# Bidirectional decayed attention, shared GEGLU network and top-two routed experts

A Trainium2 kernel in raw Bass, and a series of changes to it. Each change is traced through the code, then its result is given.

The first `nc.Block()` runs a software pipeline over `NG` groups of 1024 tokens: in each step `begin` starts a new group, while `end`, `ffn` and `tail` serve the groups one, two and three steps older. The tensor engine transposes the context, adds the scans in `sums` and runs the shared network in `upg`, `upa` and `down`; the scalar engine supplies exponentials and `gelu`; the vector engine runs the scans, routing, `geglu` and the residual sums. During some steps the sync engine loads expert weights into the two halves of `wst`, and the scalar and vector engines split each into `w1h` and `w1l`. The second block runs the routed experts on tiles of 256 sorted rows, and the third adds each token's two expert results to `acc` and stores it. Within a block, counting semaphores order the engines: each producer increments one and each consumer waits for a count computed from the group, expert or tile number.

## The inputs

The reference program's inputs, by name, type and shape:

~~~text
x: float32 [128, 64, 128]
ctx_1024: float32 [128, 64, 128]
L0_xattn_w: float32 [1, 1, 128]
L0_xattn_u: float32 [1, 1, 128]
L0_ffn_Ws1: float32 [128, 512]
L0_ffn_bs1: float32 [512]
L0_ffn_Ws2: float32 [256, 128]
L0_ffn_bs2: float32 [128]
L0_ffn_We1: float32 [12, 128, 768]
L0_ffn_be1: float32 [12, 768]
L0_ffn_We2: float32 [12, 384, 128]
L0_ffn_be2: float32 [12, 128]
L0_ffn_Wr: float32 [128, 12]
L0_ffn_br: float32 [12]
~~~

## The kernel

This version passes the check below. Parts that the changes do not touch are left out, as marked.

~~~python
from contextlib import ExitStack
import concourse.bass as bass
from concourse import mybir
ALU = mybir.AluOpType
ACT = mybir.ActivationFunctionType
AX = mybir.AxisListType
F32 = mybir.dt.float32
F16 = mybir.dt.float16
BF16 = mybir.dt.bfloat16
I32 = mybir.dt.int32
U32 = mybir.dt.uint32
PE = mybir.EngineType.PE
P = 128
EPS = 1e-5
TAU = 1.5
UP = 256.0
DOWN = 1.0 / UP
def xattn_ffn_kernel(nc, x, ctx_in, w, u, Ws1, bs1, Ws2, bs2, We1, be1, We2, be2, Wr, br, out):
    BATCH, T_LEN, C = x.shape
    E = Wr.shape[1]
    N = BATCH * T_LEN
    G = 1024
    J = G // P
    H = G // 2
    JH = H // P
    NG = N // G
    HS = Ws2.shape[0]
    HR = We2.shape[1]
    KS, KR = HS // P, HR // P
    S = 256
    NT = 2 * N // S + E - 1
    CAP = N + S
    ROW = P + 2
    W = 5
    PADROW = E * CAP
    NOWHERE = 1 << 20
# ... lines 37 to 40 left out
    sorted_d = nc.dram_tensor("sorted_rows", (E * CAP + S, ROW), F32, kind="Internal").ap()
    parts_d = nc.dram_tensor("bias_parts", (3, (E + 1) * C), BF16, kind="Internal").ap()
    y_d = nc.dram_tensor("expert_out", (2 * N, P), F32, kind="Internal").ap()
    yg_d = y_d.rearrange("(g j p k) c -> g p j (k c)", j=J, p=P, k=2)
    with ExitStack() as ctx:
        def sb(name, shape, dt):
            return ctx.enter_context(nc.sbuf_tensor(name, shape, dt))
        def ps(name, shape, dt):
            return ctx.enter_context(nc.psum_tensor(name, shape, dt))
        def sem(name):
            return ctx.enter_context(nc.semaphore(name))
# ... lines 52 to 63 left out
        NB = E * 2 * KR + 2 * KS + 2
        WROW, UROW = NB - 2, NB - 1
# ... lines 66 to 111 left out
        gl = sb("gl", [P, KS, H], F32)
        hid = sb("hid", [P, 2, KS, H], F32)
        wst = sb("wst", [P, 2, 2 * HR], F32)
        lg = sb("lg", [P, J, E], F32)
# ... lines 116 to 126 left out
        slot = sb("slot", [P, 2, J, 2], U32)
        hidw = hid[:, :, :, :].rearrange("p a k n -> p (a k n)")
        b2f = hidw[0:E + 1, 0:C]
        b2r = hidw[0:E + 1, C:2 * C]
# ... lines 131 to 141 left out
        fww = fw[:, :, :].rearrange("p a n -> p (a n)")
        tgl = fww[:, 0:KR * S].rearrange("p (k n) -> p k n", k=KR)
        nsigw = nsig[:, :, :, :].rearrange("p a j c -> p (a j c)")
        tyo = nsigw[:, 0:W * S].rearrange("p (s h c) -> p s h c", s=W, h=2)
        ekw = ek[:, :, :, :, :].rearrange("p a h v n -> p (a h v n)")
        thid = ekw[:, 0:W * KR * S].rearrange("p (s k n) -> p s k n", s=W, k=KR)
        ybuf = ekw.rearrange("p (s j k c) -> p s j k c", s=2, j=J, k=2)
        p_ct = ps("p_ct", [P, H], F32)
        p_num = ps("p_num", [P, H], F32)
        p_den = ps("p_den", [P, H], F32)
        p_xT = ps("p_xT", [P, 2, H], F16)
        p_rt = ps("p_rt", [P, 512], F32)
        p_g = ps("p_g", [P, H], F32)
        p_a = ps("p_a", [P, H], F32)
        p_y = ps("p_y", [P, H], F32)
        p_lg = p_rt[:, 0:J * E]
        p_pf = p_rt[:, 128:128 + J * E]
        p_cnt = p_rt[:, 256:256 + E]
        p_vec = p_rt[:, 384:384 + NB]
        p_tile = p_rt[0:1, 0:2 * P]
        p_tg = [p_ct, p_num, p_den]
        p_ta = [p_g, p_a, p_rt]
        p_tx = p_xT
        p_ty = p_y
        passed = sem("passed")
        x_in = [sem(f"x_in{b}") for b in range(3)]
        first_bn = sem("first_bn")
        first_mv = sem("first_mv")
        first_ln = sem("first_ln")
        first_guess = sem("first_guess")
        first_step = sem("first_step")
# ... lines 173 to 207 left out
        xTp_done = sem("xTp_done")
        xT_done = sem("xT_done")
        lgp_done = sem("lgp_done")
        rt_step = sem("rt_step")
# ... lines 212 to 246 left out
        SW_LOADS, POOL_CONSTS, DVE_CONSTS, META, TABS = 16 * 10, 18, 11, 4, 4
        LNS = 7
        def grp(i, c):
            return 2 * i + c
        def turn(i, c):
            return i + c // 2 + 1
        def steps(eng, body):
            for i in range(2):
                body(i, 0)
                body(i, 1)
            with eng.Fori(2, NG // 2) as i:
                body(i, 0)
                body(i, 1)
            body(NG // 2, 0)
            body(NG // 2, 1)
# ... lines 262 to 266 left out
        def experts(i, c):
            when = {0: (0, 1), 1: (2, 3), 2: (4, 5), 3: (6, 7), NG: (8, 9), NG + 1: (10, 11)}
            return when.get(grp(i, c), ()) if isinstance(i, int) else ()
        def ifat(eng, i, c, back, sm, value):
            if not isinstance(i, int) or grp(i, c) >= back:
                eng.wait_ge(sm, value)
        def alone(eng):
            eng.sem_inc(passed, 1)
        with nc.Block() as block:
            @block.sync
            def _(sp):
                def loads(i, c):
# ... lines 279 to 282 left out
                    sp.dma_start(ct[:, k, :, :], cg_d[g, :, :, :]).then_inc(ctx_ld[k], 16)
                def weights(i, c):
                    for e in experts(i, c):
                        if e >= 2:
                            sp.wait_ge(wlo_done, e - 1)
                        sp.dma_start(wst[:, e % 2, :], We1[e, :, :]).then_inc(w_ld[e % 2], 16)
                sp.dma_start(vrow[0:E * 2 * KR, :], be1.rearrange("e (k p) -> (e k) p", p=P)).then_inc(sw_in, 16)
                sp.dma_start(vrow[E * 2 * KR:WROW, :], bs1.rearrange("(k p) -> k p", p=P)).then_inc(sw_in, 16)
                sp.dma_start(vrow[WROW:UROW, :], w[0, :, :]).then_inc(sw_in, 16)
                sp.dma_start(vrow[UROW:NB, :], u[0, :, :]).then_inc(sw_in, 16)
# ... lines 293 to 331 left out
                def const(ins):
                    n[0] += 1
                    ins.then_inc(pool_const, 1)
                def behind(ins):
                    pool.wait_ge(pool_const, n[0])
                    const(ins())
# ... lines 338 to 437 left out
            def _(act):
# ... lines 439 to 446 left out
                def exps(i, c, h):
                    g = grp(i, c)
                    act.wait_ge(ctxT_done, 2 * g + h + 1)
                    ifat(act, i, c, 2, np_done, 2 * (g - 2) + h + 1)
                    nc.scalar.activation(ek[:, c % 2, h, 1, :], p_ct[:, :], ACT.Exp).then_inc(ek_done, 1)
# ... lines 452 to 459 left out
                def outx(i, c, h):
                    g = grp(i, c)
                    act.wait_ge(xTp_done, 2 * g + h + 1)
                    ifat(act, i, c, 1, upa_done, 4 * (g - 1) + 2 * h + 2)
                    ifat(act, i, c, 1, lgp_done, g)
                    nc.scalar.activation(xT[:, h, :, :], p_xT[:, :, :], ACT.Copy).then_inc(xT_done, 1)
                def gelu(i, c, h, f):
                    n = 4 * grp(i, c) + 2 * h + f
                    act.wait_ge(upg_done, n + 1)
                    if not (isinstance(i, int) and n <= 1):
                        act.wait_ge(hid_done, n - 1)
                    nc.scalar.activation(gl[:, f, :], (p_g, p_ct)[f][:, :], ACT.Gelu, scale=DOWN,
                                         bias=vcol[:, E * 2 * KR + KS + f:E * 2 * KR + KS + f + 1]).then_inc(gl_done, 1)
                def weigh(i, c):
                    g = grp(i, c)
                    act.wait_ge(diff_done, g + 1)
                    ifat(act, i, c, 1, meta_done, META * g)
                    nc.scalar.activation(ediff[:, :], diff[:, :], ACT.Exp, scale=1.0 / TAU).then_inc(ediff_done, 1)
                def firstguess(b):
# ... lines 479 to 482 left out
                def guess(i, c):
                    g = grp(i, c)
                    act.wait_ge(mv_done, g + 1)
                    ifat(act, i, c, 1, ln_step, LNS * g)
                    nc.scalar.activation(lnl[:, :], mv[:, :, 1], ACT.Ln, bias=epsc[:, 0:1]).then_inc(lnl_done, 1)
                    act.wait_ge(lnl_done, g + 1)
                    nc.scalar.activation(lng[:, :], lnl[:, :], ACT.Exp, scale=-0.5).then_inc(guess_done, 1)
                def weights(i, c):
                    for e in experts(i, c):
                        act.wait_ge(w_ld[e % 2], 16 * (e // 2 + 1))
                        nc.scalar.activation(w1h[:, e * 2 * HR:(e + 1) * 2 * HR], wst[:, e % 2, :], ACT.Copy,
                                             scale=UP).then_inc(whi_done, 1)
                def sigmoids(i, c):
                    k, g = c % 2, grp(i, c)
                    for b in range(3):
                        if isinstance(i, int) and g == batches[b][0]:
                            act.wait_ge(first_step, LNS * (b + 1))
                    ifat(act, i, c, 2, den_done, 2 * (g - 2) + 2)
                    alone(act)
                    for j in range(J):
# ... lines 503 to 506 left out
                def normed(i, c):
                    k, g = c % 2, grp(i, c)
                    act.wait_ge(ln_step, LNS * (g + 1))
                    ifat(act, i, c, 1, lo_done, g)
                    alone(act)
                    for j in range(J):
# ... lines 513 to 515 left out
                def high(i, c):
                    k, g = c % 2, grp(i, c)
                    act.wait_ge(xn_done, g + 1)
                    ifat(act, i, c, 2, xTp_done, 2 * (g - 2) + 2)
                    ifat(act, i, c, 2, scat[k], 16 * 2 * J * (turn(i, c) - 1))
                    alone(act)
                    nc.scalar.activation(rows[:, k, :, 0, 0:C // 2].bitcast(F16), xn[:, :, :],
                                         ACT.Copy).then_inc(hi_done, 1)
                def body(i, c):
                    begin, end, ffn, tail = stages(i, c)
                    if end:
                        reciprocal(i, c - 1, 1)
                    if begin:
                        exps(i, c, 0)
                    if ffn:
                        outx(i, c - 2, 0)
                        outx(i, c - 2, 1)
                    if begin:
                        exps(i, c, 1)
                    weights(i, c)
                    if end:
                        guess(i, c - 1)
                    if isinstance(i, int) and grp(i, c) == 0:
                        firstguess(0)
                    if begin:
                        sigmoids(i, c)
                    if end:
                        normed(i, c - 1)
                    if end:
                        high(i, c - 1)
                    if ffn:
                        weigh(i, c - 2)
                    if begin:
                        reciprocal(i, c, 0)
                    if isinstance(i, int) and grp(i, c) in (0, 1):
                        firstguess(grp(i, c) + 1)
                    if ffn:
                        nc.scalar.preload_act_table_set("gelu_and_others")
                        gelu(i, c - 2, 0, 0)
                        gelu(i, c - 2, 0, 1)
                        gelu(i, c - 2, 1, 0)
                        gelu(i, c - 2, 1, 1)
                        if end:
                            nc.scalar.preload_act_table_set("natural_log_exp_and_others")
                steps(act, body)
            @block.vector
            def _(dve):
                n = [0]
                def const(ins, wait=True):
                    n[0] += 1
                    ins.then_inc(dve_const, 1)
                    if wait:
                        dve.wait_ge(dve_const, n[0])
                dve.wait_ge(sw_in, SW_LOADS)
                dve.wait_ge(act_const, 4)
                dve.wait_ge(pool_const, POOL_CONSTS)
                const(nc.vector.tensor_copy(decay[:, :], ewu[:, 0:1].to_broadcast([P, 2 * H + 1])))
                const(nc.vector.memset(decay[:, 0:2 * H + 1:T_LEN], 0.0), False)
                const(nc.vector.tensor_scalar(diagu[:, :], identf[:, :], ewu[:, 1:2], None, ALU.mult), False)
                const(nc.vector.tensor_scalar(vup[:, :], vcol[:, :], UP, None, ALU.mult), False)
                const(nc.vector.scalar_tensor_tensor(s1l[:, :], s1f[:, :], UP, s1h[:, :], ALU.mult, ALU.subtract), False)
                const(nc.vector.scalar_tensor_tensor(wrl[:, :], wrf[:, :], UP, wrh[:, :], ALU.mult, ALU.subtract), False)
# ... lines 578 to 588 left out
                def scan(i, c, h):
                    g = grp(i, c)
                    dve.wait_ge(ekv_done, 2 * g + h + 1)
                    ifat(dve, i, c, 1, np_done, 2 * (g - 1) + h + 1)
                    src = ek[:, c % 2, h, :, :].rearrange("p v n -> p (v n)")
                    nc.vector.tensor_tensor_scan(fw[:, h, 1:2 * H + 1], decay[:, 0:2 * H], src, 0.0,
# ... lines 595 to 602 left out
                def back(a):
                    p, (_, m) = a.ap[0], a.ap[-1]
                    return bass.AP(a.tensor, a.offset + m - 1, [list(p), [-1, m]])
                def den(i, c, h):
                    k, g = c % 2, grp(i, c)
                    dve.wait_ge(dp_done, 2 * g + h + 1)
                    dve.wait_ge(nsig_done, g + 1)
                    if not (isinstance(i, int) and g == 0 and h == 0):
                        dve.wait_ge(x2_done, 2 * g + h)
                    nc.vector.scalar_tensor_tensor(dens[:, :], nsig[:, k, h * JH:(h + 1) * JH, :].rearrange("p j c -> p (j c)"),
                                                   1.0, p_den[:, :], ALU.add, ALU.mult).then_inc(den_done, 1)
# ... lines 614 to 625 left out
                def add(i, c, h):
                    g = grp(i, c)
                    n = 2 * g + h
                    dve.wait_ge(newton, 2 * n + 2)
                    at = acc[:, bass.ds(g * J + h * JH, JH), :].rearrange("p j c -> p (j c)")
                    nc.vector.tensor_tensor(at, at, rcp[:, :], ALU.subtract).then_inc(x2_done, 1)
                def geglu(i, c, h, f):
                    g = grp(i, c)
                    n = 4 * g + 2 * h + f
                    dve.wait_ge(upa_done, n + 1)
                    dve.wait_ge(gl_done, n + 1)
                    ifat(dve, i, c, 1, yp_done, 2 * (g - 1) + h + 1)
                    if isinstance(i, int) and n == 0:
                        dve.wait_ge(parts_out, 16)
                        dve.wait_ge(first_step, 3 * LNS)
                    nc.vector.scalar_tensor_tensor(hid[:, h, f, :], p_a[:, :], vup[:, E * 2 * KR + f:E * 2 * KR + f + 1],
                                                   gl[:, f, :], ALU.add, ALU.mult).then_inc(hid_done, 1)
                def addffn(i, c, h):
                    g = grp(i, c)
                    dve.wait_ge(yp_done, 2 * g + h + 1)
                    at = acc[:, bass.ds(g * J + h * JH, JH), :].rearrange("p j c -> p (j c)")
                    nc.vector.scalar_tensor_tensor(at, p_y[:, :], DOWN, at, ALU.mult, ALU.add).then_inc(acc_done, 1)
                def logits(i, c):
                    g = grp(i, c)
                    dve.wait_ge(lgp_done, g + 1)
                    ifat(dve, i, c, 1, rt_step, 5 * g)
                    ifat(dve, i, c, 1, tab_step, TABS * g)
                    ifat(dve, i, c, 1, meta_done, META * g)
                    nc.vector.scalar_tensor_tensor(lg[:, :, :], p_lg.rearrange("p (j e) -> p j e", e=E), DOWN,
                                                   brb[:, None, :].to_broadcast([P, J, E]), ALU.mult, ALU.add).then_inc(rt_step, 1)
                def best(i, c):
# ... lines 657 to 662 left out
                def which(i, c):
# ... lines 664 to 666 left out
                    for j in range(J):
                        ins = nc.vector.max_index(topi[:, j, :], top[:, j, :], lg[:, j, :])
                    ifat(dve, i, c, 1, ediff_done, g)
                    nc.vector.tensor_tensor(diff[:, :], top[:, :, 1], top[:, :, 0], ALU.subtract).then_inc(diff_done, 1)
                    ins.then_inc(rt_step, 1)
# ... lines 672 to 675 left out
                    dve.wait_ge(rt_step, 5 * g + 4)
                    ifat(dve, i, c, 1, pf_done, g)
                    nc.vector.tensor_tensor(both[:, :, :], oneh[:, :, 0, :], oneh[:, :, 1, :], ALU.add).then_inc(both_done, 1)
                def assign(i, c):
# ... lines 680 to 718 left out
                def stats(i, c):
# ... lines 720 to 731 left out
                    ins.then_inc(mv_done, 1)
                def weights(i, c):
                    for e in experts(i, c):
                        dve.wait_ge(whi_done, e + 1)
                        nc.vector.scalar_tensor_tensor(w1l[:, e * 2 * HR:(e + 1) * 2 * HR], wst[:, e % 2, :], UP,
                                                       w1h[:, e * 2 * HR:(e + 1) * 2 * HR],
                                                       ALU.mult, ALU.subtract).then_inc(wlo_done, 1)
# ... lines 739 to 742 left out
                def body(i, c):
                    begin, end, ffn, tail = stages(i, c)
                    s = grp(i, c)
                    if end:
                        quotient(i, c - 1, 1)
                    if begin:
                        ekv(i, c, 0)
                    if end:
# ... lines 751 to 753 left out
                    if end:
                        add(i, c - 1, 1)
                        stats(i, c - 1)
                    if begin:
                        scan(i, c, 0)
                    if ffn:
                        logits(i, c - 2)
                    if begin:
                        cutoff(i, c, 0)
                    if isinstance(i, int) and s == 0:
                        firststats(0)
                    if ffn:
                        best(i, c - 2)
                    if begin:
                        ekv(i, c, 1)
                    if ffn:
                        which(i, c - 2)
                    if begin:
                        scan(i, c, 1)
                    if ffn:
                        assign(i, c - 2)
                    if begin:
                        cutoff(i, c, 1)
                        den(i, c, 0)
                    if isinstance(i, int) and s in (0, 1):
                        firststats(s + 1)
                    if ffn:
                        weigh(i, c - 2)
                    if end:
                        second(i, c - 1)
                    if begin:
                        quotient(i, c, 0)
                        refine(i, c, 0)
                        add(i, c, 0)
                    if tail and not begin:
                        addffn(i, c - 3, 1)
                    if isinstance(i, int) and s == NG + 1:
                        table()
                    if not begin:
                        weights(i, c)
                    if ffn:
                        geglu(i, c - 2, 0, 0)
                    if tail and begin:
                        addffn(i, c - 3, 1)
                    if begin:
                        den(i, c, 1)
                        weights(i, c)
                    if ffn:
                        geglu(i, c - 2, 0, 1)
                    if ffn:
                        geglu(i, c - 2, 1, 0)
                        geglu(i, c - 2, 1, 1)
                def table():
                    n = [TABS * NG]
                    def link(ins):
                        n[0] += 1
                        ins.then_inc(tab_step, 1)
                        dve.wait_ge(tab_step, n[0])
                    def row(k):
                        return tab[:, k, :]
                    def col(k):
                        return tcol[:, k:k + 1]
                    dve.wait_ge(cnt_done, 1)
                    link(nc.vector.tensor_copy(counts[:, :], p_cnt))
                    nc.vector.tensor_tensor(padat[:, :], counts[0:1, :], ebase[0:1, :], ALU.add).then_inc(tab_done, 1)
                    link(nc.vector.tensor_scalar(tabi[:, 0, :], counts[:, :], float(S - 1), None, ALU.add))
                    link(nc.vector.tensor_scalar(tabi[:, 1, :], tabi[:, 0, :], S.bit_length() - 1, None,
                                                 ALU.logical_shift_right))
                    link(nc.vector.tensor_copy(row(0), tabi[:, 1, :]))
                    link(nc.vector.memset(row(2), 1.0))
                    link(nc.vector.tensor_tensor_scan(row(1), row(2), row(0), 0.0, ALU.mult, ALU.add))
                    link(nc.vector.tensor_tensor(row(3), row(1), row(0), ALU.subtract))
                    link(nc.vector.scalar_tensor_tensor(row(4), row(3), -float(S), ebase[:, :], ALU.mult, ALU.add))
                    link(nc.vector.tensor_scalar(row(5), row(1), tileno[:, 0:1], None, ALU.is_le))
                    link(nc.vector.tensor_reduce(col(2), row(5), AX.X, ALU.add))
                    link(nc.vector.tensor_scalar(row(2), eidx[:, :], col(2), None, ALU.is_equal))
                    link(nc.vector.tensor_tensor(row(3), row(2), row(4), ALU.mult))
                    link(nc.vector.tensor_reduce(col(3), row(3), AX.X, ALU.add))
                    link(nc.vector.scalar_tensor_tensor(col(4), tileno[:, :], float(S), col(3), ALU.mult, ALU.add))
                    link(nc.vector.tensor_scalar(col(5), tileno[:, :], -float(S), float(PADROW), ALU.mult, ALU.add))
                    link(nc.vector.tensor_scalar(col(0), col(2), float(E), None, ALU.is_ge))
                    link(nc.vector.scalar_tensor_tensor(col(1), col(5), col(0), col(4), ALU.mult, ALU.add))
                    nc.vector.tensor_scalar(col(0), col(2), float(E - 1), None, ALU.min).then_inc(tcol_done, 1)
                    dve.wait_ge(trow_done, 1)
                    for table_, a in ((tileE, 0), (tileR, P)):
                        nc.vector.tensor_copy(table_[:, :, 0:W], p_tile[:, a:a + NT].rearrange(
                            "p (r k) -> p r k", k=W)).then_inc(tab_done, 1)
                        nc.vector.tensor_copy(table_[:, 1:NT // W, W], p_tile[:, a + W - 1:a + NT - 1:W]).then_inc(tab_done, 1)
                    nc.vector.memset(tileE[:, 0, W:W + 1], 0).then_inc(tab_done, 1)
# ... lines 843 to 846 left out
            def _(pe):
# ... lines 848 to 852 left out
                def ctxT(i, c, h):
                    k, g = c % 2, grp(i, c)
                    if h == 0:
                        pe.wait_ge(ctx_ld[k], 16 * turn(i, c))
                    if not (isinstance(i, int) and g == 0 and h == 0):
                        pe.wait_ge(ekv_done, 2 * g + h)
                    if h == 0:
                        ifat(pe, i, c, 3, gl_done, 4 * (g - 2))
                    for j in range(JH):
                        ins = nc.tensor.transpose(p_ct[:, j * P:(j + 1) * P], ct[:, k, h * JH + j, :], identf[:, :])
                    ins.then_inc(ctxT_done, 1)
                def sums(i, c, h, v):
                    k, g = c % 2, grp(i, c)
                    n = 2 * g + h
                    bank, done, used = ((p_num, np_done, quo_done), (p_den, dp_done, den_done))[v]
                    pe.wait_ge(scan_done, n + 1)
                    if not (isinstance(i, int) and n == 0):
                        pe.wait_ge(used, n)
                    for j in range(JH):
                        to = bank[:, j * P:(j + 1) * P]
                        a = v * H + j * P
                        nc.tensor.matmul(to, fw[:, h, a:a + P], identf[:, :], start=True, stop=False)
                        nc.tensor.matmul(to, bw[:, h, a + 1:a + 1 + P], identf[:, :], start=False, stop=False)
                        ins = nc.tensor.matmul(to, ek[:, k, h, v, j * P:(j + 1) * P], diagu[:, :],
                                               start=False, stop=True)
                    ins.then_inc(done, 1)
                def turnx(i, c, h):
                    k, g = c % 2, grp(i, c)
                    pe.wait_ge(lo_done, g + 1)
                    if not (isinstance(i, int) and g == 0 and h == 0):
                        pe.wait_ge(xT_done, 2 * g + h)
                    for l in range(2):
                        for j in range(JH):
                            ins = nc.tensor.transpose(
                                p_xT[:, l, j * P:(j + 1) * P],
                                rows[:, k, h * JH + j, 0, l * (C // 2):(l + 1) * (C // 2)].bitcast(F16), identh[:, :])
                    ins.then_inc(xTp_done, 1)
                def router(i, c):
                    g = grp(i, c)
                    pe.wait_ge(xT_done, 2 * g + 2)
                    ifat(pe, i, c, 1, slot_done, g)
                    for j in range(J):
                        xh = xT[:, j // JH, 0, (j % JH) * P:(j % JH + 1) * P]
                        xl = xT[:, j // JH, 1, (j % JH) * P:(j % JH + 1) * P]
                        to = p_lg[:, j * E:(j + 1) * E]
                        nc.tensor.matmul(to, xh, wrh[:, :], start=True, stop=False)
                        nc.tensor.matmul(to, xh, wrl[:, :], start=False, stop=False)
                        ins = nc.tensor.matmul(to, xl, wrh[:, :], start=False, stop=True)
                    ins.then_inc(lgp_done, 1)
                def prefix(i, c):
                    g = grp(i, c)
                    pe.wait_ge(both_done, g + 1)
                    ifat(pe, i, c, 1, slot_done, g)
                    nc.tensor.matmul(p_pf, before[:, :], both[:, :, :].rearrange("p j e -> p (j e)"), start=True, stop=False)
                    for j in range(J - 1):
                        nc.tensor.matmul(p_pf[:, (j + 1) * E:J * E], ones[:, :],
                                         both[:, j:j + 1, :].to_broadcast([P, J - 1 - j, E]), start=False, stop=False)
                    nc.tensor.matmul(p_pf, ones[:, :], hist[:, None, :].to_broadcast([P, J, E]),
                                     start=False, stop=True).then_inc(pf_done, 1)
                def up(bank, off, i, c, h, f):
                    cols = slice(off + f * P, off + (f + 1) * P)
                    nc.tensor.matmul(bank[:, :], s1h[:, cols], xT[:, h, 0, :], start=True, stop=False)
                    nc.tensor.matmul(bank[:, :], s1h[:, cols], xT[:, h, 1, :], start=False, stop=False)
                    return nc.tensor.matmul(bank[:, :], s1l[:, cols], xT[:, h, 0, :], start=False, stop=True)
                def upg(i, c, h, f):
                    g = grp(i, c)
                    n = 4 * g + 2 * h + f
                    pe.wait_ge(xT_done, 2 * g + h + 1)
                    if f == 1 and h == 0:
                        pe.wait_ge(ekv_done, min(2 * (g + 2) + 2, 2 * NG) if isinstance(i, int) else 2 * (g + 2) + 2)
                    if not (isinstance(i, int) and n <= 1):
                        pe.wait_ge(gl_done, n - 1)
                    up((p_g, p_ct)[f], HS, i, c, h, f).then_inc(upg_done, 1)
                def upa(i, c, h, f):
                    g = grp(i, c)
                    n = 4 * g + 2 * h + f
                    pe.wait_ge(xT_done, 2 * g + h + 1)
                    if not (isinstance(i, int) and n == 0):
                        pe.wait_ge(hid_done, n)
                    up(p_a, 0, i, c, h, f).then_inc(upa_done, 1)
                def down(i, c, h):
                    g = grp(i, c)
                    pe.wait_ge(hid_done, 4 * g + 2 * h + 2)
                    if not (isinstance(i, int) and g == 0 and h == 0):
                        pe.wait_ge(acc_done, 2 * g + h)
                    for j in range(JH):
                        to = p_y[:, j * P:(j + 1) * P]
                        for f in range(KS):
                            nc.tensor.matmul(to, hid[:, h, f, j * P:(j + 1) * P], s2[:, f, :], start=(f == 0), stop=False)
                        ins = nc.tensor.matmul(to, ones[0:3, :], b2s[:, E * C:(E + 1) * C], start=False, stop=True)
                    ins.then_inc(yp_done, 1)
                def body(i, c):
                    begin, end, ffn, tail = stages(i, c)
                    if isinstance(i, int) and grp(i, c) == 3:
                        pe.wait_ge(parts_in, 16)
                    if begin:
                        ctxT(i, c, 0)
                    if ffn:
                        turnx(i, c - 2, 0)
                    if tail:
                        down(i, c - 3, 0)
                    if ffn:
                        turnx(i, c - 2, 1)
                    if begin:
                        ctxT(i, c, 1)
                    if ffn:
                        router(i, c - 2)
                        upg(i, c - 2, 0, 0)
                        upa(i, c - 2, 0, 0)
                    if tail:
                        down(i, c - 3, 1)
                    if begin:
                        sums(i, c, 0, 1)
                    if ffn:
                        prefix(i, c - 2)
                    if begin:
                        sums(i, c, 0, 0)
                    if ffn:
                        upg(i, c - 2, 0, 1)
                    if isinstance(i, int) and grp(i, c) == NG + 1:
                        table()
                    if begin:
                        sums(i, c, 1, 1)
                    if ffn:
                        upg(i, c - 2, 1, 0)
                    if begin:
                        sums(i, c, 1, 0)
                    if ffn:
                        upa(i, c - 2, 0, 1)
                        upg(i, c - 2, 1, 1)
                        upa(i, c - 2, 1, 0)
                        upa(i, c - 2, 1, 1)
                def table():
                    pe.wait_ge(tab_step, TABS * NG)
                    nc.tensor.matmul(p_cnt, ones[:, :], hist[:, :], start=True, stop=True).then_inc(cnt_done, 1)
                    pe.wait_ge(tcol_done, 1)
                    for k in range(2):
                        ins = nc.tensor.transpose(p_tile[:, k * P:(k + 1) * P], tcol[:, k:k + 1], identf[:, :])
                    ins.then_inc(trow_done, 1)
                steps(pe, body)
                for h in range(2):
                    down(NG // 2 - 1, 1, h)
        def tiles(eng, kind, table, low, high, body):
            def round_of(i, first, last):
                count = W + 1 if kind == PE else W
                entries = table[0:1, i, 0:count] if isinstance(i, int) else \
# ... lines 999 to 1011 left out
        with nc.Block() as block:
            @block.sync
            def _(sp):
                def body(i, c, row, first, last):
                    if not first:
                        sp.wait_ge(t_out[c], 32 * i)
                    sp.dma_start(tin[:, c, :, :], sorted_d[bass.ds(row[c], S), :].rearrange("(h p) r -> p h r", p=P)
                                 ).then_inc(t_in[c], 16)
                tiles(sp, mybir.EngineType.SP, tileR, 0, PADROW, body)
            @block.tensor
            def _(pe):
                def turnx(i, c):
                    t = W * i + c
                    pe.wait_ge(t_in[c % W], 16 * (i + c // W + 1))
                    if not (isinstance(i, int) and t == 0):
                        pe.wait_ge(tx_done, t)
                    for l in range(2):
# ... lines 1029 to 1032 left out
                    ins.then_inc(txp_done, 1)
                def up(i, c, k, e, first):
                    t = W * i + c
                    if k == 0:
                        pe.wait_ge(tx_done, t + 1)
                    if not (first and c == 0):
                        pe.wait_ge(thid_done, KR * (t - 1) + k + 1)
                    xh, xl = txT[:, c, 0, :], txT[:, c, 1, :]
                    for bank, off, done in ((p_tg[k], KR + k, tg_done), (p_ta[k], k, ta_done)):
                        to = bank[:, 0:S]
                        cols = bass.ds(e * (2 * HR) + off * P, P)
                        nc.tensor.matmul(to, w1h[:, cols], xh, start=True, stop=False)
                        nc.tensor.matmul(to, w1h[:, cols], xl, start=False, stop=False)
                        nc.tensor.matmul(to, w1l[:, cols], xh, start=False, stop=True).then_inc(done, 1)
                def down(i, c, e):
                    t = W * i + c
                    pe.wait_ge(thid_done, KR * t + KR)
                    if not (isinstance(i, int) and t == 0):
                        pe.wait_ge(ty_done, t)
                    for h in range(2):
                        to = p_ty[:, h * P:(h + 1) * P]
                        for k in range(KR):
                            nc.tensor.matmul(to, thid[:, c % W, k, h * P:(h + 1) * P],
                                             w2[:, bass.ds(e * KR + k, 1), :], start=(k == 0), stop=False)
                        ins = nc.tensor.matmul(to, ones[0:3, :], b2s[:, bass.ds(e * C, C)], start=False, stop=True)
                    ins.then_inc(typ_done, 1)
# ... lines 1059 to 1074 left out
            def _(act):
                def outx(i, c, first):
                    t = W * i + c
                    act.wait_ge(txp_done, t + 1)
                    if not (first and c < W):
                        act.wait_ge(ta_done, KR * (t - W) + KR)
                    nc.scalar.activation(txT[:, c % W, :, :], p_tx[:, 0, 0:2 * S].rearrange("p (l n) -> p l n", l=2),
                                         ACT.Copy).then_inc(tx_done, 1)
                def body(i, c, expert, first, last):
                    t, e = W * i + c, expert[c]
                    if first and c == 0:
                        outx(i, 0, first)
                        outx(i, 1, first)
                    for k in range(KR):
                        act.wait_ge(tg_done, KR * t + k + 1)
                        if not (first and c == 0):
                            act.wait_ge(thid_done, KR * (t - 1) + k + 1)
                        alone(act)
                        nc.scalar.activation(tgl[:, k, :], p_tg[k][:, 0:S], ACT.Gelu, scale=DOWN,
                                             bias=vcol[:, bass.ds(e * (2 * KR) + KR + k, 1)]).then_inc(tgl_done, 1)
                        if k == 1 and not (last and c + 2 >= W):
                            outx(i, c + 2, first)
                tiles(act, mybir.EngineType.Activation, tileE, 0, E - 1, body)
            @block.vector
            def _(dve):
                def outy(i, c, first):
                    t = W * i + c
                    dve.wait_ge(typ_done, t + 1)
                    if not (isinstance(i, int) and t < W):
                        dve.wait_ge(t_out[c % W], 32 * (i + c // W))
                    for h in range(2):
                        ins = nc.vector.tensor_scalar(tyo[:, c % W, h, :], p_ty[:, h * P:(h + 1) * P],
                                                      tin[:, c % W, h, P:P + 1], None, ALU.mult)
                    ins.then_inc(ty_done, 1)
                def body(i, c, expert, first, last):
                    t, e = W * i + c, expert[c]
                    for k in range(KR):
                        dve.wait_ge(ta_done, KR * t + k + 1)
                        dve.wait_ge(tgl_done, KR * t + k + 1)
                        if not first:
                            dve.wait_ge(typ_done, t - W + 1)
                        nc.vector.scalar_tensor_tensor(thid[:, c, k, :], p_ta[k][:, 0:S],
                                                       vup[:, bass.ds(e * (2 * KR) + k, 1)], tgl[:, k, :],
                                                       ALU.add, ALU.mult).then_inc(thid_done, 1)
                        if k == 1 and not (first and c == 0):
                            outy(i, c - 1, first)
                    if last and c == W - 1:
                        outy(i, c, first)
                tiles(dve, mybir.EngineType.DVE, tileE, 0, E - 1, body)
            @block.gpsimd
            def _(pool):
                def body(i, c, first, last):
                    pool.wait_ge(ty_done, W * i + c + 1)
                    alone(pool)
                    for h in range(2):
                        pool.indirect_dma_start(
                            out=y_d, out_offset=bass.IndirectOffsetOnAxis(ap=tin[:, c, h, P + 1:P + 2].bitcast(U32), axis=0),
                            in_=tyo[:, c, h, :], in_offset=None, bounds_check=2 * N - 1, oob_is_err=False
                        ).then_inc(t_out[c], 16)
                for c in range(W):
                    body(0, c, True, False)
                with pool.Fori(1, NT // W) as i:
                    for c in range(W):
                        body(i, c, False, False)
                for c in range(W):
                    pool.wait_ge(t_out[c], 32 * (NT // W))
        with nc.Block() as block:
            @block.sync
            def _(sp):
                def load(i, c):
                    g = grp(i, c)
                    if not (isinstance(i, int) and g < 2):
                        sp.wait_ge(sum_done, g - 1)
                    sp.dma_start(ybuf[:, c % 2, :, :, :].rearrange("p j k c -> p j (k c)"),
                                 yg_d[g, :, :, :]).then_inc(y_in[c % 2], 16)
                def store(i, c):
                    g = grp(i, c)
                    sp.wait_ge(sum_done, g + 1)
                    sp.dma_start(og_d[g, :, :, :], acc[:, bass.ds(g * J, J), :]).then_inc(out_done, 16)
                load(0, 0)
                load(0, 1)
                with sp.Fori(1, NG // 2) as i:
                    for c in range(2):
                        load(i, c)
                        store(i, c - 2)
                store(NG // 2 - 1, 0)
                store(NG // 2 - 1, 1)
                sp.wait_ge(out_done, 16 * NG)
            @block.vector
            def _(dve):
                with dve.Fori(0, NG // 2) as i:
                    for c in range(2):
                        g = grp(i, c)
                        at = acc[:, bass.ds(g * J, J), :]
                        dve.wait_ge(y_in[c], 16 * (i + 1))
                        nc.vector.tensor_tensor(at, at, ybuf[:, c, :, 0, :], ALU.add).then_inc(add1, 1)
                        dve.wait_ge(add1, g + 1)
                        nc.vector.tensor_tensor(at, at, ybuf[:, c, :, 1, :], ALU.add).then_inc(sum_done, 1)
_INS = ['x', 'ctx_1024', 'L0_xattn_w', 'L0_xattn_u', 'L0_ffn_Ws1', 'L0_ffn_bs1', 'L0_ffn_Ws2', 'L0_ffn_bs2',
        'L0_ffn_We1', 'L0_ffn_be1', 'L0_ffn_We2', 'L0_ffn_be2', 'L0_ffn_Wr', 'L0_ffn_br']
def kernel(**inputs):
# ... lines 1176 to 1181 left out
    for name in _INS:
        a = _np.ascontiguousarray(inputs[name])
        arrays[f"in_{name}_dram"] = a
        args.append(nc.dram_tensor(f"in_{name}_dram", a.shape, _mybir.dt.from_np(a.dtype), kind="ExternalInput").ap())
    shape = inputs['x'].shape
    args.append(nc.dram_tensor("out_0_dram", shape, _mybir.dt.float32, kind="ExternalOutput").ap())
# ... lines 1188 to 1191 left out
~~~

## The check

Each version is built for the chip and then run in the instruction-level simulator with its race detector on. The run must end, and the outputs must be finite and agree with the reference within bounds. A version can fail by a data race (a PSUM bank conflict among them), a semaphore race, a deadlock, NaN or inf, wrong values, a read of memory that it has not written, or a refusal by the build. The simulator fills memory that was never written with NaN and refuses most reads of bytes that still belong to an earlier tile.

## Change 1, to the kernel above

~~~diff
--- before.py
+++ after.py
@@ -154,6 +154,7 @@
         p_g = ps("p_g", [P, H], F32)
         p_a = ps("p_a", [P, H], F32)
         p_y = ps("p_y", [P, H], F32)
+        p_xTf = p_xT[:, :, :].rearrange("p a n -> p (a n)").bitcast(F32)
         p_lg = p_rt[:, 0:J * E]
         p_pf = p_rt[:, 128:128 + J * E]
         p_cnt = p_rt[:, 256:256 + E]
@@ -638,7 +639,7 @@
                     if isinstance(i, int) and n == 0:
                         dve.wait_ge(parts_out, 16)
                         dve.wait_ge(first_step, 3 * LNS)
-                    nc.vector.scalar_tensor_tensor(hid[:, h, f, :], p_a[:, :], vup[:, E * 2 * KR + f:E * 2 * KR + f + 1],
+                    nc.vector.scalar_tensor_tensor(hid[:, h, f, :], (p_a, p_xTf)[f][:, :], vup[:, E * 2 * KR + f:E * 2 * KR + f + 1],
                                                    gl[:, f, :], ALU.add, ALU.mult).then_inc(hid_done, 1)
                 def addffn(i, c, h):
                     g = grp(i, c)
@@ -793,13 +794,12 @@
                         weights(i, c)
                     if ffn:
                         geglu(i, c - 2, 0, 0)
+                        geglu(i, c - 2, 0, 1)
                     if tail and begin:
                         addffn(i, c - 3, 1)
                     if begin:
                         den(i, c, 1)
                         weights(i, c)
-                    if ffn:
-                        geglu(i, c - 2, 0, 1)
                     if ffn:
                         geglu(i, c - 2, 1, 0)
                         geglu(i, c - 2, 1, 1)
@@ -881,6 +881,7 @@
                     pe.wait_ge(lo_done, g + 1)
                     if not (isinstance(i, int) and g == 0 and h == 0):
                         pe.wait_ge(xT_done, 2 * g + h)
+                    ifat(pe, i, c, 1, hid_done, 4 * g)
                     for l in range(2):
                         for j in range(JH):
                             ins = nc.tensor.transpose(
@@ -926,10 +927,10 @@
                 def upa(i, c, h, f):
                     g = grp(i, c)
                     n = 4 * g + 2 * h + f
-                    pe.wait_ge(xT_done, 2 * g + h + 1)
-                    if not (isinstance(i, int) and n == 0):
-                        pe.wait_ge(hid_done, n)
-                    up(p_a, 0, i, c, h, f).then_inc(upa_done, 1)
+                    pe.wait_ge(xT_done, 2 * g + 2)
+                    if not (isinstance(i, int) and n <= 1):
+                        pe.wait_ge(hid_done, n - 1)
+                    up((p_a, p_xTf)[f], 0, i, c, h, f).then_inc(upa_done, 1)
                 def down(i, c, h):
                     g = grp(i, c)
                     pe.wait_ge(hid_done, 4 * g + 2 * h + 2)
~~~

The change puts the f=1 half of `upa` into the `p_xT` bank through an fp32 view, adjusts the waits in `upa` and `turnx`, and moves `geglu(0, 1)` ahead of `addffn` and `den(1)`. Two things are to be checked: whether every use of `p_xT` is finished before `turnx` or `upa` overwrites it, and whether `upa_done` can reach `geglu(0, 1)`'s count before `den(1)` runs.

`p_xT` holds 2 × 512 fp16 values, 2048 bytes per partition, and `p_xTf` names that same bank. The Trainium skill (PSUM — Partial Sum Buffer) states that two engines on one bank and quadrant at once collide whatever bytes they touch. In group g `outx` reads the bank twice and brings `xT_done` to 2g+2; `upa` waits for that count. Its second f = 1 call, n = 4g+3, also waits for `hid_done` at 4g+2, which covers the read of n = 4g+1. The next group's `turnx` waits for `hid_done` at 4(g+1), all four `geglu` calls. Every overwrite follows the reads.

`geglu(i, c - 2, 0, 1)` waits for `upa_done` at 4g+2, in the step that begins group s = g+2. Ahead of `upa(i, c - 2, 0, 1)` stand `sums(i, c, 1, 1)`, waiting for `den_done` at 2s+1, and `sums(i, c, 1, 0)`, waiting for `quo_done` at 2s+1. The vector step calls `den(i, c, 0)` and `quotient(i, c, 0)` before any `geglu`. `den(i, c, 1)` supplies count 2s+2, which `sums` first asks for one step later. `down(i, c - 3, 1)`, also ahead, asks for `acc_done` at 2(g-1)+1, not for the 2g that `addffn(i, c - 3, 1)` gives.

Verdict: it passes the check.

Result: the version passed the check.

## Change 2, on top of change 1

~~~diff
--- before.py
+++ after.py
@@ -794,15 +794,17 @@
                         weights(i, c)
                     if ffn:
                         geglu(i, c - 2, 0, 0)
-                        geglu(i, c - 2, 0, 1)
                     if tail and begin:
                         addffn(i, c - 3, 1)
+                    if ffn:
+                        geglu(i, c - 2, 0, 1)
                     if begin:
                         den(i, c, 1)
-                        weights(i, c)
                     if ffn:
                         geglu(i, c - 2, 1, 0)
                         geglu(i, c - 2, 1, 1)
+                    if begin:
+                        weights(i, c)
                 def table():
                     n = [TABS * NG]
                     def link(ins):
@@ -970,18 +972,20 @@
                         sums(i, c, 0, 0)
                     if ffn:
                         upg(i, c - 2, 0, 1)
+                        upa(i, c - 2, 0, 1)
                     if isinstance(i, int) and grp(i, c) == NG + 1:
                         table()
+                    if ffn:
+                        upg(i, c - 2, 1, 0)
                     if begin:
                         sums(i, c, 1, 1)
                     if ffn:
-                        upg(i, c - 2, 1, 0)
+                        upa(i, c - 2, 1, 0)
+                    if ffn:
+                        upg(i, c - 2, 1, 1)
                     if begin:
                         sums(i, c, 1, 0)
                     if ffn:
-                        upa(i, c - 2, 0, 1)
-                        upg(i, c - 2, 1, 1)
-                        upa(i, c - 2, 1, 0)
                         upa(i, c - 2, 1, 1)
                 def table():
                     pe.wait_ge(tab_step, TABS * NG)
~~~

The change interleaves the `upg` and `upa` calls with `sums` on the tensor engine, and on the vector engine moves `geglu(0, 1)` behind `addffn` and `weights` to the end of the step. Two things are to be checked: whether `upa(0, 1)`'s `hid_done` count is reached without vector work that follows `table()`, and whether `wlo_done` from the later `weights` still releases each `wst` load.

On the vector engine `table()` runs in step NG+1 ahead of `geglu(i, c - 2, 0, 0)` and waits for `cnt_done`, which the tensor engine's `table()` gives. `upa(i, c - 2, 0, 1)` now stands before that call. There g = NG-1 and n = 4g+1, so `pe.wait_ge(hid_done, n - 1)` asks for 4(NG-1). Each group adds four, so step NG's last `geglu` reaches it. `upg(i, c - 2, 0, 1)` asks for `gl_done` at 4(NG-1), also the previous group's. Nothing behind the vector `table()` is needed.

The load of expert e ≥ 2 waits for `wlo_done` at e-1, which expert e-2 of the preceding pair supplies. Experts 6 and 7 in step 3 need 5 and 6, given at the end of vector step 2. The `geglu` calls now ahead of that `weights` need step 2's `gelu` calls, and the scalar engine has its step-2 `weights` before those. That one needs loads 4 and 5, released in step 1. The chain runs back to experts 0 and 1, whose loads wait for nothing.

Verdict: it passes the check.

Result: the version passed the check.

## Change 3, to the kernel above

~~~diff
--- before.py
+++ after.py
@@ -532,7 +532,8 @@
                         outx(i, c - 2, 1)
                     if begin:
                         exps(i, c, 1)
-                    weights(i, c)
+                    if not begin:
+                        weights(i, c)
                     if end:
                         guess(i, c - 1)
                     if isinstance(i, int) and grp(i, c) == 0:
@@ -557,6 +558,8 @@
                         gelu(i, c - 2, 1, 1)
                         if end:
                             nc.scalar.preload_act_table_set("natural_log_exp_and_others")
+                    if begin:
+                        weights(i, c)
                 steps(act, body)
             @block.vector
             def _(dve):
@@ -795,14 +798,15 @@
                         geglu(i, c - 2, 0, 0)
                     if tail and begin:
                         addffn(i, c - 3, 1)
+                    if ffn:
+                        geglu(i, c - 2, 0, 1)
                     if begin:
                         den(i, c, 1)
-                        weights(i, c)
-                    if ffn:
-                        geglu(i, c - 2, 0, 1)
                     if ffn:
                         geglu(i, c - 2, 1, 0)
                         geglu(i, c - 2, 1, 1)
+                    if begin:
+                        weights(i, c)
                 def table():
                     n = [TABS * NG]
                     def link(ins):
~~~

The change moves `weights` to the end of every `begin` step on the scalar and vector engines, and puts `geglu(0, 1)` ahead of `den(1)`. Two things are to be checked: whether the `w_ld`, `whi_done` and `wlo_done` waits on `wst` form no cycle across steps, and whether the tensor engine reaches `upa(0, 1)` without needing `den_done` from `den(1)`.

Expert e passes along one chain. The vector `weights` waits for `whi_done` at e+1; the scalar `weights` of the same step waits for `w_ld[e % 2]` at 16(e//2+1); the load waits for `wlo_done` at e-1, given for expert e-2 one pair earlier. In front of the scalar `weights` now stands `gelu(i, c - 2, 1, 1)`, which asks for `hid_done` at 4g+2. That count comes from `geglu(i, c - 2, 0, 1)`, ahead of the vector `weights`. Each wait points to an earlier call of the step or to the preceding pair, and experts 0 and 1 load freely, so no circle closes.

With s = g+2, the tensor engine has two calls of group s between `upg(i, c - 2, 0, 1)` and `upa(i, c - 2, 0, 1)`. `sums(i, c, 1, 1)` asks for `den_done` at 2s+1, from `den(i, c, 0)`; `sums(i, c, 1, 0)` asks for `quo_done` at 2s+1, from the half-0 quotient. `upa` asks for `hid_done` at 4g+1, from `geglu(i, c - 2, 0, 0)`. All three vector calls precede `geglu(i, c - 2, 0, 1)`; count 2s+2 from `den(i, c, 1)` is not among them.

Verdict: it passes the check.

Result: the version passed the check.

## Change 4, on top of change 2

~~~diff
--- before.py
+++ after.py
@@ -794,17 +794,15 @@
                         weights(i, c)
                     if ffn:
                         geglu(i, c - 2, 0, 0)
+                        geglu(i, c - 2, 0, 1)
                     if tail and begin:
                         addffn(i, c - 3, 1)
-                    if ffn:
-                        geglu(i, c - 2, 0, 1)
                     if begin:
                         den(i, c, 1)
+                        weights(i, c)
                     if ffn:
                         geglu(i, c - 2, 1, 0)
                         geglu(i, c - 2, 1, 1)
-                    if begin:
-                        weights(i, c)
                 def table():
                     n = [TABS * NG]
                     def link(ins):
~~~

The change reorders only the vector engine's step, placing `geglu(0, 1)` ahead of `addffn` and `weights` between `den(1)` and `geglu(1, 0)`. Two things are to be checked: whether `upa_done` and `gl_done` reach `geglu(0, 1)`'s counts without `acc_done` from the `addffn` now behind it, and whether `whi_done` reaches `weights`' count without `hid_done` from the later `geglu` calls.

For group g, `geglu(i, c - 2, 0, 1)` waits for `upa_done` and `gl_done` at 4g+2. `upa(i, c - 2, 0, 1)` asks for `xT_done` at 2g+2 and `hid_done` at 4g, the total after the previous step; `gelu` asks for `upg_done` at 4g+2 and `hid_done` at 4g. Ahead of `upa` on the tensor engine stands `down(i, c - 3, 1)`, which asks for `acc_done` at 2(g-1)+1. The `addffn(i, c - 3, 1)` now behind gives count 2g, and `down` asks for 2g only when it opens group g, one step later. Both counts arrive while that `addffn` is pending.

`weights` waits for `whi_done` at e+1. The scalar step calls its `weights` after `exps(i, c, 1)` and before all four `gelu` calls. In front of it `outx` asks for `xTp_done` up to 2g+2, and the `turnx` behind that count asks for `hid_done` at 4g. The load asks for `wlo_done` at e-1, from the preceding pair. The later `geglu` calls give 4g+3 and 4g+4, which none of these waits asks for.

Verdict: it passes the check.

Result: the version passed the check.

## Change 5, to the kernel above

~~~diff
--- before.py
+++ after.py
@@ -796,10 +796,11 @@
                     if tail and begin:
                         addffn(i, c - 3, 1)
                     if begin:
+                        weights(i, c)
+                    if ffn:
+                        geglu(i, c - 2, 0, 1)
+                    if begin:
                         den(i, c, 1)
-                        weights(i, c)
-                    if ffn:
-                        geglu(i, c - 2, 0, 1)
                     if ffn:
                         geglu(i, c - 2, 1, 0)
                         geglu(i, c - 2, 1, 1)
~~~

The change reorders the vector engine's step so that `weights` comes first, then `geglu(0, 1)`, then `den(1)`. Two things are to be checked: whether `whi_done` reaches `weights`' count without anything from `geglu(0, 1)` or `den(1)` of that step, and whether the tensor engine gets through both second-half `sums` calls to `upa(0, 1)` before `den(1)` has signalled `den_done`.

The vector `weights` waits for `whi_done` at e+1, given by the scalar `weights` that the step calls right after `exps(i, c, 1)`. That call waits for `w_ld[e % 2]`, and the load behind it for `wlo_done` at e-1, from the preceding pair of experts. With s = g+2, `exps(i, c, 1)` asks for `ctxT_done` at 2s+2, whose `ctxT` asks for `ekv_done` at 2s+1, and `outx` asks for `upa_done` up to 4(g-1)+4. None of these is `hid_done` at 4g+2 or `den_done` at 2s+2, which the two calls now behind `weights` give.

On the tensor engine `sums(i, c, 1, 1)` asks for `scan_done` at 2s+2 and `den_done` at 2s+1; `sums(i, c, 1, 0)` asks for `quo_done` at 2s+1. The vector step calls `scan(i, c, 1)`, `den(i, c, 0)` and `quotient(i, c, 0)` before its first `geglu`. Between the two `sums`, `upg(i, c - 2, 1, 0)` asks for `gl_done` at 4g+1. `upa(i, c - 2, 0, 1)` then asks for `hid_done` at 4g+1, from `geglu(i, c - 2, 0, 0)`. It is reached with `den_done` still at 2s+1.

Verdict: it passes the check.

Result: the version passed the check.
